# Rebalancing the Mamba scan across the Scalar, Vector and Pool engines: decay post-add, gating and layer-norm affine moved, tanh ring partly in PSUM, deeper lookahead

A Trainium2 kernel in raw Bass, reviewed for correctness before it was run.

## The reference

~~~python
import numpy as np
import jax
import jax.numpy as jnp
def _softmax(x, axis=-1):
    return jax.nn.softmax(x, axis=axis)
def _gelu(x):
    return jax.nn.gelu(x, approximate=True)
def _silu(x):
    return jax.nn.silu(x)
def _sigmoid(x):
    return jax.nn.sigmoid(x)
def _layernorm(x, axis=-1, eps=1e-05):
    m = jnp.mean(x, axis=axis, keepdims=True)
    v = jnp.var(x, axis=axis, keepdims=True)
    return (x - m) / jnp.sqrt(v + eps)
def _scatter_add(tgt, idx, src, axis=0):
    return tgt.at[idx].add(src)
def _segment_sum(src, seg, n):
    return jax.ops.segment_sum(src, seg, n)
kernel_name = 'mk_seq_preln_d1_jaxref_r4_d149d0'
def setup_inputs(seed: int=0):
    np.random.seed(seed)
    _w = jnp.asarray
    def _L0_attn_setup():
        import jax, jax.numpy as jnp
        import numpy as np
        from jax import lax
        D_MODEL = 256
        N_LAYERS = 4
        EXPAND = 2
        D_INNER = EXPAND * D_MODEL
        D_STATE = 16
        D_CONV = 4
        DT_RANK = (D_MODEL + 15) // 16
        BATCH = 2
        SEQ = 256
        LN_EPS = 1e-05
        def _layer_norm(x, w, b):
            mu = jnp.mean(x, axis=-1, keepdims=True)
            var = jnp.mean(jnp.square(x - mu), axis=-1, keepdims=True)
            return (x - mu) * lax.rsqrt(var + LN_EPS) * w + b
        def _selective_scan(u, delta, A, Bm, Cm, D_skip):
            b = u.shape[0]
            def step(h, inp):
                u_t, d_t, B_t, C_t = inp
                dA = jnp.exp(d_t[..., None] * A)
                h = h * dA + (d_t * u_t)[..., None] * B_t[:, None, :]
                y = jnp.einsum('bdn,bn->bd', h, C_t)
                return (h, y)
            h0 = jnp.zeros((b, u.shape[2], A.shape[1]), u.dtype)
            xs = (jnp.swapaxes(u, 0, 1), jnp.swapaxes(delta, 0, 1), jnp.swapaxes(Bm, 0, 1), jnp.swapaxes(Cm, 0, 1))
            _, ys = lax.scan(step, h0, xs)
            return jnp.swapaxes(ys, 0, 1) + u * D_skip
        def _mamba(x, in_w, cw, cb, xp_w, dt_w, dt_b, A_log, D_skip, out_w):
            L = x.shape[1]
            xz = jnp.einsum('bld,ed->ble', x, in_w)
            xs, z = jnp.split(xz, 2, axis=-1)
            xp = jnp.pad(xs, ((0, 0), (D_CONV - 1, 0), (0, 0)))
            xc = cb + sum((xp[:, k:k + L, :] * cw[:, k] for k in range(D_CONV)))
            xc = jax.nn.silu(xc)
            dbl = jnp.einsum('bld,ed->ble', xc, xp_w)
            dt, Bm, Cm = jnp.split(dbl, [DT_RANK, DT_RANK + D_STATE], axis=-1)
            delta = jax.nn.softplus(jnp.einsum('blr,dr->bld', dt, dt_w) + dt_b)
            A = -jnp.exp(A_log)
            y = _selective_scan(xc, delta, A, Bm, Cm, D_skip)
            y = y * jax.nn.silu(z)
            return jnp.einsum('bli,oi->blo', y, out_w)
        key = jax.random.key(seed)
        ks = jax.random.split(key, 10)
        s = 0.02
        x = jax.random.normal(ks[0], (BATCH, SEQ, D_MODEL), jnp.float32)
        in_proj_w = jax.random.normal(ks[1], (N_LAYERS, 2 * D_INNER, D_MODEL), jnp.float32) * s
        conv_w = jax.random.normal(ks[2], (N_LAYERS, D_INNER, D_CONV), jnp.float32) * 0.1
        conv_b = jnp.zeros((N_LAYERS, D_INNER), jnp.float32)
        x_proj_w = jax.random.normal(ks[3], (N_LAYERS, DT_RANK + 2 * D_STATE, D_INNER), jnp.float32) * s
        dt_proj_w = jax.random.normal(ks[4], (N_LAYERS, D_INNER, DT_RANK), jnp.float32) * s
        dt = jax.random.uniform(ks[5], (N_LAYERS, D_INNER), jnp.float32, 0.001, 0.1)
        dt_proj_b = dt + jnp.log(-jnp.expm1(-dt))
        A_log = jnp.broadcast_to(jnp.log(jnp.arange(1, D_STATE + 1, dtype=jnp.float32)), (N_LAYERS, D_INNER, D_STATE)).copy()
        D_skip = jnp.ones((N_LAYERS, D_INNER), jnp.float32)
        out_proj_w = jax.random.normal(ks[6], (N_LAYERS, D_MODEL, D_INNER), jnp.float32) * s
        ln_w = jnp.ones((N_LAYERS, D_MODEL), jnp.float32)
        ln_b = jnp.zeros((N_LAYERS, D_MODEL), jnp.float32)
        return {'x': x, 'in_proj_w': in_proj_w, 'conv_w': conv_w, 'conv_b': conv_b, 'x_proj_w': x_proj_w, 'dt_proj_w': dt_proj_w, 'dt_proj_b': dt_proj_b, 'A_log': A_log, 'D_skip': D_skip, 'out_proj_w': out_proj_w, 'ln_w': ln_w, 'ln_b': ln_b}
    _L0_attn_in = _L0_attn_setup()
    def _L0_ffn_setup():
        import jax, jax.numpy as jnp
        import numpy as np
        BLOCK = 16
        _GRID = jnp.array([0.0, 0.5, 1.0, 1.5, 2.0, 3.0, 4.0, 6.0], dtype=jnp.float32)
        _MID = jnp.array([0.25, 0.75, 1.25, 1.75, 2.5, 3.5, 5.0], dtype=jnp.float32)
        def fp4_quant_dequant(x):
            shape = x.shape
            xb = x.reshape(shape[:-1] + (shape[-1] // BLOCK, BLOCK))
            scale = jnp.max(jnp.abs(xb), axis=-1, keepdims=True) / 6.0
            scale = jnp.maximum(scale, jnp.float32(1e-12))
            xn = xb / scale
            idx = jnp.searchsorted(_MID, jnp.abs(xn))
            q = _GRID[idx] * jnp.sign(xn) * scale
            return q.reshape(shape)
        def fp4_linear(x, w):
            xq = fp4_quant_dequant(x)
            wq = fp4_quant_dequant(w)
            return jnp.einsum('bsk,nk->bsn', xq, wq)
        key = jax.random.key(seed)
        k1, k2, k3, k4 = jax.random.split(key, 4)
        H, I = (256, 704)
        x = jax.random.normal(k1, (4, 1024, H), dtype=jnp.float32)
        w_gate = jax.random.normal(k2, (I, H), dtype=jnp.float32) * 0.02
        w_up = jax.random.normal(k3, (I, H), dtype=jnp.float32) * 0.02
        w_down = jax.random.normal(k4, (H, I), dtype=jnp.float32) * 0.02
        return {'x': x, 'w_gate': w_gate, 'w_up': w_up, 'w_down': w_down}
    _L0_ffn_in = _L0_ffn_setup()
    _d = {'L0_attn_x': _L0_attn_in['x'], 'L0_attn_in_proj_w': _L0_attn_in['in_proj_w'], 'L0_attn_conv_w': _L0_attn_in['conv_w'], 'L0_attn_conv_b': _L0_attn_in['conv_b'], 'L0_attn_x_proj_w': _L0_attn_in['x_proj_w'], 'L0_attn_dt_proj_w': _L0_attn_in['dt_proj_w'], 'L0_attn_dt_proj_b': _L0_attn_in['dt_proj_b'], 'L0_attn_A_log': _L0_attn_in['A_log'], 'L0_attn_D_skip': _L0_attn_in['D_skip'], 'L0_attn_out_proj_w': _L0_attn_in['out_proj_w'], 'L0_attn_ln_w': _L0_attn_in['ln_w'], 'L0_attn_ln_b': _L0_attn_in['ln_b'], 'L0_ffn_w_gate': _L0_ffn_in['w_gate'], 'L0_ffn_w_up': _L0_ffn_in['w_up'], 'L0_ffn_w_down': _L0_ffn_in['w_down']}
    _x0 = _d['L0_attn_x']
    _d['L0_attn_x'] = jax.random.normal(jax.random.fold_in(jax.random.key(seed), 1), (4, 2048, 256), dtype=_x0.dtype)
    del _x0
    return _d
def reference(L0_attn_x, L0_attn_in_proj_w, L0_attn_conv_w, L0_attn_conv_b, L0_attn_x_proj_w, L0_attn_dt_proj_w, L0_attn_dt_proj_b, L0_attn_A_log, L0_attn_D_skip, L0_attn_out_proj_w, L0_attn_ln_w, L0_attn_ln_b, L0_ffn_w_gate, L0_ffn_w_up, L0_ffn_w_down):
    def _L0_attn_ref(x, in_proj_w, conv_w, conv_b, x_proj_w, dt_proj_w, dt_proj_b, A_log, D_skip, out_proj_w, ln_w, ln_b):
        import jax, jax.numpy as jnp
        import numpy as np
        from jax import lax
        D_MODEL = 256
        N_LAYERS = 4
        EXPAND = 2
        D_INNER = EXPAND * D_MODEL
        D_STATE = 16
        D_CONV = 4
        DT_RANK = (D_MODEL + 15) // 16
        BATCH = 2
        SEQ = 256
        LN_EPS = 1e-05
        def _layer_norm(x, w, b):
            mu = jnp.mean(x, axis=-1, keepdims=True)
            var = jnp.mean(jnp.square(x - mu), axis=-1, keepdims=True)
            return (x - mu) * lax.rsqrt(var + LN_EPS) * w + b
        def _selective_scan(u, delta, A, Bm, Cm, D_skip):
            b = u.shape[0]
            def step(h, inp):
                u_t, d_t, B_t, C_t = inp
                dA = jnp.exp(d_t[..., None] * A)
                h = h * dA + (d_t * u_t)[..., None] * B_t[:, None, :]
                y = jnp.einsum('bdn,bn->bd', h, C_t)
                return (h, y)
            h0 = jnp.zeros((b, u.shape[2], A.shape[1]), u.dtype)
            xs = (jnp.swapaxes(u, 0, 1), jnp.swapaxes(delta, 0, 1), jnp.swapaxes(Bm, 0, 1), jnp.swapaxes(Cm, 0, 1))
            _, ys = lax.scan(step, h0, xs)
            return jnp.swapaxes(ys, 0, 1) + u * D_skip
        def _mamba(x, in_w, cw, cb, xp_w, dt_w, dt_b, A_log, D_skip, out_w):
            L = x.shape[1]
            xz = jnp.einsum('bld,ed->ble', x, in_w)
            xs, z = jnp.split(xz, 2, axis=-1)
            xp = jnp.pad(xs, ((0, 0), (D_CONV - 1, 0), (0, 0)))
            xc = cb + sum((xp[:, k:k + L, :] * cw[:, k] for k in range(D_CONV)))
            xc = jax.nn.silu(xc)
            dbl = jnp.einsum('bld,ed->ble', xc, xp_w)
            dt, Bm, Cm = jnp.split(dbl, [DT_RANK, DT_RANK + D_STATE], axis=-1)
            delta = jax.nn.softplus(jnp.einsum('blr,dr->bld', dt, dt_w) + dt_b)
            A = -jnp.exp(A_log)
            y = _selective_scan(xc, delta, A, Bm, Cm, D_skip)
            y = y * jax.nn.silu(z)
            return jnp.einsum('bli,oi->blo', y, out_w)
        for i in range(N_LAYERS):
            y = _mamba(x, in_proj_w[i], conv_w[i], conv_b[i], x_proj_w[i], dt_proj_w[i], dt_proj_b[i], A_log[i], D_skip[i], out_proj_w[i])
            x = _layer_norm(y + x, ln_w[i], ln_b[i])
        return x
    def _L0_ffn_ref(x, w_gate, w_up, w_down):
        import jax, jax.numpy as jnp
        import numpy as np
        BLOCK = 16
        _GRID = jnp.array([0.0, 0.5, 1.0, 1.5, 2.0, 3.0, 4.0, 6.0], dtype=jnp.float32)
        _MID = jnp.array([0.25, 0.75, 1.25, 1.75, 2.5, 3.5, 5.0], dtype=jnp.float32)
        def fp4_quant_dequant(x):
            shape = x.shape
            xb = x.reshape(shape[:-1] + (shape[-1] // BLOCK, BLOCK))
            scale = jnp.max(jnp.abs(xb), axis=-1, keepdims=True) / 6.0
            scale = jnp.maximum(scale, jnp.float32(1e-12))
            xn = xb / scale
            idx = jnp.searchsorted(_MID, jnp.abs(xn))
            q = _GRID[idx] * jnp.sign(xn) * scale
            return q.reshape(shape)
        def fp4_linear(x, w):
            xq = fp4_quant_dequant(x)
            wq = fp4_quant_dequant(w)
            return jnp.einsum('bsk,nk->bsn', xq, wq)
        gate = fp4_linear(x, w_gate)
        y = fp4_linear(x, w_up)
        h = jax.nn.silu(gate) * y
        return fp4_linear(h, w_down)
    x = L0_attn_x
    x = x + _L0_attn_ref(_layernorm(x, axis=-1), L0_attn_in_proj_w, L0_attn_conv_w, L0_attn_conv_b, L0_attn_x_proj_w, L0_attn_dt_proj_w, L0_attn_dt_proj_b, L0_attn_A_log, L0_attn_D_skip, L0_attn_out_proj_w, L0_attn_ln_w, L0_attn_ln_b)
    x = x + _L0_ffn_ref(_layernorm(x, axis=-1), L0_ffn_w_gate, L0_ffn_w_up, L0_ffn_w_down)
    return x
_drawn_inputs = setup_inputs
def setup_inputs(seed=0):
    import zlib
    import numpy as np
    out = dict(_drawn_inputs(seed))
    spreads = {'L0_attn_conv_b': (0.0, 0.8),
     'L0_attn_D_skip': (1.0, 0.6),
     'L0_attn_ln_w': (1.0, 0.2),
     'L0_attn_ln_b': (0.0, 0.1)}
    factors = {'L0_attn_in_proj_w': 8.0,
     'L0_attn_conv_w': 8.0,
     'L0_attn_x_proj_w': 8.0,
     'L0_attn_dt_proj_w': 8.0,
     'L0_attn_dt_proj_b': 8.0,
     'L0_attn_A_log': 8.0,
     'L0_attn_out_proj_w': 8.0,
     'L0_ffn_w_gate': 4.019,
     'L0_ffn_w_up': 3.915,
     'L0_ffn_w_down': 3.896}
    for name, (base, spread) in spreads.items():
        noise = np.random.default_rng([zlib.crc32(name.encode()), seed]).standard_normal(out[name].shape)
        drawn = base * np.exp(spread * noise) if base else spread * noise
        out[name] = jnp.asarray(drawn.astype(out[name].dtype))
    for name, factor in factors.items():
        out[name] = (out[name] * factor).astype(out[name].dtype)
    return out
~~~

## The kernel before

This version passed the check below.

Parts that the change does not touch are left out, as marked.

~~~python
from contextlib import ExitStack
import concourse.bass as bass
from concourse import mybir
F32 = mybir.dt.float32
BF16 = mybir.dt.bfloat16
U32 = mybir.dt.uint32
ALU = mybir.AluOpType
ACT = mybir.ActivationFunctionType
AX_X = mybir.AxisListType.X
P = 128
T = 512
NT = T // P
EPS = 1e-5
ROUND = 1.5 * 2.0 ** 23
EXP_LN = "natural_log_exp_and_others"
EXP_TANH = "exp_and_others"
SILU_TANH = "silu_and_others"
SIGMOID = "sigmoid_and_others"
RING_DA = 8
RING_TH = 4
RING_H = 8
RING_BU = 2
RING_HC = 2
AHEAD_EXP = 5
AHEAD_DA = 2
AHEAD_B = 2
BEHIND_SUM = 3
def positive(count):
    return not isinstance(count, int) or count > 0
def newton_root(dve, step, base, ve, guess, tmp, root, done):
    dve.tensor_tensor(tmp, guess, guess, ALU.mult).then_inc(step, 1)
    dve.wait_ge(step, base + 1)
    dve.tensor_tensor(tmp, tmp, ve, ALU.mult).then_inc(step, 1)
    dve.wait_ge(step, base + 2)
    dve.tensor_scalar(tmp, tmp, -0.5, 1.5, ALU.mult, ALU.add).then_inc(step, 1)
    dve.wait_ge(step, base + 3)
    dve.tensor_tensor(root, tmp, guess, ALU.mult).then_inc(done, 1)
def mean_variance(dve, step, base, st, count, mean, diff, ve, done):
    dve.tensor_tensor(mean, st[:, :, 1], st[:, :, 4], ALU.add).then_inc(step, 1)
    dve.tensor_tensor(diff, st[:, :, 1], st[:, :, 4], ALU.subtract).then_inc(step, 1)
    dve.tensor_tensor(ve, st[:, :, 2], st[:, :, 5], ALU.add).then_inc(step, 1)
    dve.wait_ge(step, base + 3)
    dve.tensor_scalar(mean, mean, 0.5, None, ALU.mult).then_inc(step, 1)
    dve.scalar_tensor_tensor(diff, diff, 0.25, diff, ALU.mult, ALU.mult).then_inc(step, 1)
    dve.tensor_scalar(ve, ve, 1.0 / count, EPS, ALU.mult, ALU.add).then_inc(step, 1)
    dve.wait_ge(step, base + 6)
    dve.tensor_tensor(ve, ve, diff, ALU.add).then_inc(done, 1)
def normalise_input(nc, x, xbuf, CH, sem, x_stored):
    xv = x.rearrange("(c t p) d -> c p t d", t=NT, p=P)
    ov = xbuf.rearrange("(c t p) d -> c p t d", t=NT, p=P)
    D = x.shape[1]
    with ExitStack() as ctx:
        def sb(name, shape):
            return ctx.enter_context(nc.sbuf_tensor(name, shape, F32))
# ... lines 55 to 64 left out
        def _(sp):
            sp.dma_start(xt[:, 0], xv[0]).then_inc(loaded[0], 16)
            sp.dma_start(xt[:, 1], xv[1]).then_inc(loaded[1], 16)
            with sp.Fori(0, CH // 2) as i:
                for b in range(2):
                    sp.wait_ge(normed, 2 * i + b + 1)
                    sp.dma_start(ov[2 * i + b], xt[:, b]).then_inc(x_stored, 16)
                    sp.wait_ge(x_stored, 16 * (2 * i + b) + 16)
# ... lines 73 to 85 left out
        def _(dve):
            with dve.Fori(0, CH // 2) as i:
                for b in range(2):
# ... lines 89 to 97 left out
                    for t in range(NT):
                        ins = dve.tensor_scalar(xt[:, b, t], xt[:, b, t], mean[:, b, t:t + 1], root[:, t:t + 1],
                                                ALU.subtract, ALU.mult)
                    ins.then_inc(normed, 1)
def mamba_layers(nc, xbuf, w, NL, L, sem, x_stored):
    TOK, D = xbuf.shape
    CH = TOK // T
    CS = L // T
    TOT = NL * CH
    DI = w["inw"].shape[2] // 2 // (D // P)
    KD = D // P
    DB = DI // P
    NS = w["sel"].shape[1] // P
    R = w["dtw"].shape[1]
    NU = DB * NS
    NP = w["par"].shape[2]
    assert R == NS == 16 and TOT % 2 == 0 and TOT >= 4 and CH >= 4
    C_A, C_D, C_W, C_CB, C_DB, C_H = 0, NU, NU + DB, NU + 5 * DB, NU + 6 * DB, NU + 7 * DB
    xv = xbuf.rearrange("(c t p) d -> c p t d", t=NT, p=P)
    with ExitStack() as ctx:
        def sb(name, shape, dt=F32):
            return ctx.enter_context(nc.sbuf_tensor(name, shape, dt))
# ... lines 120 to 133 left out
        xs = sb("xs", [P, DB, T + 3])
        xc = sb("xc", [P, 2, DB, T])
        sz = sb("sz", [P, 2, DB, T])
        delta = sb("delta", [P, 2, DB, T])
        du = sb("du", [P, 2, DB, T])
        dtc = sb("dtc", [2 * NS, T])
        bsp = sb("bsp", [P, 2, T], BF16)
        below1, poly, log = (sb(n, [P, 2, T]) for n in ("below1", "poly", "log"))
        rest = poly[:, 1, :]
        c_all = sb("c_all", [P, NS, T])
        dA = sb("dA", [P, RING_DA, T])
        th = sb("th", [P, RING_TH, T])
        bu = sb("bu", [P, RING_BU, T])
        h = sb("h", [P, RING_H, T])
        hc = sb("hc", [P, RING_HC, T])
        carry = sb("carry", [P, NU])
        st, mean, diff = sb("stats", [P, NT, 6]), sb("mean", [P, NT]), sb("diff", [P, NT])
        ve, lnv, guess, tmp, root = (sb(n, [P, NT]) for n in ("ve", "lnv", "guess", "tmp", "root"))
        c_dram = nc.dram_tensor("c_dram", (2, NS, T), F32, kind="Internal").ap()
        def bank(name):
            return ctx.enter_context(nc.psum_tensor(name, [P, T], F32))
        B_all = [bank("B_all0"), bank("B_all1")]
        acc = [bank("acc0"), bank("acc1")]
        W = [bank("work0"), bank("work1")]
        consts = sem("consts")
        x_loaded, res_loaded = sem("x_loaded"), sem("res_loaded")
        pre_w, post_w = sem("pre_w"), sem("post_w")
        c_stored = sem("c_stored")
        c_loaded = [sem(f"c_loaded{k}") for k in range(4)]
        t_ready, xT_copied = sem("t_ready"), sem("xT_copied")
        xs_ready, xs_copied, tap, halo = (sem(n) for n in ("xs_ready", "xs_copied", "tap", "halo"))
        z_ready, z_done, xc_ready = sem("z_ready"), sem("z_done"), sem("xc_ready")
        p_ready, dtc_ready, b1_ready, rest1_ready, b2_ready, b_ready = (
            sem(n) for n in ("p_ready", "dtc_ready", "b1_ready", "rest1_ready", "b2_ready", "b_ready"))
# ... lines 168 to 189 left out
        def turns(eng, turn):
# ... lines 191 to 194 left out
            turn(TOT - 1, 1)
        def unit(g, par_, u):
            if u < 0:
                return None if isinstance(g, int) and g == 0 else (
# ... lines 199 to 202 left out
            return g, par_, u // NS, u % NS, NU * g + u
        def is_first(g):
            return isinstance(g, int) and g == 0
        def is_last(g):
            return isinstance(g, int) and g == TOT - 1
        @block.sync
        def _(sp):
# ... lines 210 to 225 left out
            def load_post(n, layer):
                layer = ready(layer)
                sp.dma_start(outw[:], w["outw"][layer]).then_inc(post_w, 16)
                sp.dma_start(lnw[:], w["lnw"][layer].partition_broadcast(P)).then_inc(post_w, 16)
                sp.dma_start(lnb[:], w["lnb"][layer].partition_broadcast(P)).then_inc(post_w, 16)
            def store_c(n, p_):
                sp.wait_ge(dtc_ready, n + 1)
                sp.dma_start(c_dram[p_], dtc[NS:2 * NS, :]).then_inc(c_stored, 16)
                sp.wait_ge(c_stored, 16 * (n + 1))
            def load_c(n, p_, k):
                if positive(NU * n - NS + 4 * k + 4):
                    sp.wait_ge(hc_ready, NU * n - NS + 4 * k + 4)
                sp.dma_start(c_all[:, 4 * k:4 * k + 4, :],
                             c_dram[p_, 4 * k:4 * k + 4].partition_broadcast(P)).then_inc(c_loaded[k], 16)
            def finish(n, layer_starts, layer):
                c = ready(n % CH)
                sp.wait_ge(x_stored, 16 * (CH + n))
                sp.dma_start(x_res[:], xv[c]).then_inc(res_loaded, 16)
                if layer_starts is True:
                    load_post(n, layer)
                elif layer_starts is not False:
                    with sp.If(layer_starts):
                        load_post(n, layer)
                sp.wait_ge(x_ready, n + 1)
                sp.dma_start(xv[c], x_res[:]).then_inc(x_stored, 16)
            for src, dst in ((w["par"], par[:]), (w["keep"], keep[:]), (w["sel"], dA[:, 0:NS * P // T, :].rearrange("p a t -> p (a t)")), (w["ident"], ident[:])):
                sp.dma_start(dst, src).then_inc(consts, 16)
# ... lines 253 to 273 left out
            finish(TOT - 1, False, NL - 1)
            sp.wait_ge(x_stored, 16 * (CH + TOT))
        @block.tensor
        def _(pe):
# ... lines 278 to 288 left out
            def sum_states(at):
# ... lines 290 to 292 left out
                if s == 0:
                    if positive(DB * n + q - 1):
                        pe.wait_ge(acc_read, DB * n + q - 1)
                pe.wait_ge(hc_ready, U + 1)
                pe.matmul(acc[q % 2][:], ident[:], hc[:, s % RING_HC, :], start=s == 0, stop=s == NS - 1,
                          skip_group_check=True).then_inc(summed, 1)
            def transpose_x(n, d):
                if d == 0:
# ... lines 301 to 306 left out
            def project_in(n, e, z):
                if z:
                    if e < 2:
                        pe.wait_ge(xs_copied, DB * n + 3 + e)
                    else:
                        pe.wait_ge(z_done, DB * n + e - 1)
                else:
                    if e == 0:
# ... lines 315 to 322 left out
                for k in range(KD):
                    ins = pe.matmul(W[e % 2][:], inw[:, k, z * DI + e * P:z * DI + (e + 1) * P], xT[:, k, :],
                                    start=k == 0, stop=k == KD - 1)
                ins.then_inc(z_ready if z else xs_ready, 1)
            def project_x(n, p_):
                pe.wait_ge(xc_ready, DB * (n + 1))
                pe.wait_ge(z_done, DB * n + 3)
                for k in range(DB):
                    ins = pe.matmul(W[0][:], xpw[:, k, :], xc[:, p_, k, :], start=k == 0, stop=k == DB - 1)
                ins.then_inc(p_ready, 1)
            def project_dt(n, e):
                if e == 0:
                    pe.wait_ge(dtc_ready, n + 1)
                    pe.wait_ge(z_done, DB * n + DB)
                elif e == 1:
                    pe.wait_ge(b1_ready, n + 1)
# ... lines 339 to 344 left out
            def project_out(n, p_, j):
                if j == 0:
                    pe.wait_ge(y_ready, DB * (n + 1))
                    pe.wait_ge(post_w, 48 * layer_of(n) + 48)
                for t in range(2 * j, 2 * j + 2):
                    for k in range(DB):
# ... lines 351 to 365 left out
            def turn(g, par_):
                nxt, other = g + 1, 1 - par_
                for u in range(NU):
# ... lines 369 to 373 left out
                    if not is_first(g):
                        if u in (8, 9):
                            if is_last(g):
                                pe.wait_ge(dt_read, DB * TOT)
                            else:
                                pe.wait_ge(xT_copied, KD * nxt + u - 7)
# ... lines 380 to 393 left out
            for j in range(2):
                if positive(2 * (TOT - 2) + j + 1):
                    pe.wait_ge(o_read, 2 * (TOT - 2) + j + 1)
                project_out(TOT - 1, 1, j)
        @block.scalar
        def _(act):
            def exp_tanh(at):
                if at is None:
                    return
                n, p_, q, s, U = at
                if s == 0:
                    act.wait_ge(delta_ready, DB * n + q + 1)
                if positive(U - RING_DA + 1):
                    act.wait_ge(scanned, U - RING_DA + 1)
                act.activation(dA[:, s % RING_DA, :], delta[:, p_, q, :], ACT.Exp,
                               scale=cur[:, p_, C_A + NS * q + s:C_A + NS * q + s + 1])
                if positive(U - RING_TH + 1):
                    act.wait_ge(refined, U - RING_TH + 1)
                act.activation(th[:, s % RING_TH, :], delta[:, p_, q, :], ACT.Tanh,
                               scale=cur[:, p_, C_H + NS * q + s:C_H + NS * q + s + 1]).then_inc(exp_ready, 1)
            def copy_xT(n, d):
                act.wait_ge(t_ready, KD * n + d + 1)
                if d == 0:
                    if positive(DB * n):
                        act.wait_ge(z_ready, DB * n)
                act.copy(xT[:, d, :], W[d][:]).then_inc(xT_copied, 1)
            def copy_xs(n, e):
                act.wait_ge(xs_ready, DB * n + e + 1)
                act.wait_ge(halo, DB * n + e + 2)
                act.copy(xs[:, e, 3:T + 3], W[e % 2][:]).then_inc(xs_copied, 1)
            def silu_z(n, p_, e):
                act.wait_ge(z_ready, DB * n + e + 1)
                if positive(2 * (n - 1)):
                    act.wait_ge(o_ready, 2 * (n - 1))
                act.activation(sz[:, p_, e, :], W[e % 2][:], ACT.Silu).then_inc(z_done, 1)
            def tanh_xc(n, p_, e):
                act.wait_ge(tap, 4 * (DB * n + e) + 4)
                if positive(NU * (n - 1)):
                    act.wait_ge(bu_ready, NU * (n - 1))
                act.activation(du[:, p_, e, :], xc[:, p_, e, :], ACT.Tanh).then_inc(tanh_ready, 1)
            def silus(n, p_):
                act.preload_act_table_set(SILU_TANH)
# ... lines 436 to 455 left out
            def delta_linear(n, p_, e):
# ... lines 457 to 463 left out
                act.activation(delta[:, p_, e, :], W[(e + 1) % 2][:], ACT.Abs, bias=bias)
                act.activation(du[:, p_, e, :], W[(e + 1) % 2][:], ACT.Relu, bias=bias).then_inc(dt_read, 1)
            def sigmoids(n, p_):
                act.preload_act_table_set(SIGMOID)
# ... lines 468 to 494 left out
            act.wait_ge(consts, 64)
            act.copy(sel[:].rearrange("p n m -> p (n m)"), dA[:, 0:NS * P // T, :].rearrange("p a t -> p (a t)")).then_inc(a_ready, 1)
            act.wait_ge(a_step, 4)
            act.activation(a_exp, a_rest, ACT.Exp, scale=0.25).then_inc(a_ready, 1)
# ... lines 499 to 506 left out
            copy_proj(0, 0)
            second_part(0, 0)
            for e in range(DB):
                delta_linear(0, 0, e)
            sigmoids(0, 0)
            for pair in range(DB // 2):
                delta_logs(0, 0, pair)
            for u in range(AHEAD_EXP):
                exp_tanh(unit(0, 0, u))
            def turn(g, par_):
                nxt, other = g + 1, 1 - par_
                for u in range(NU):
                    exp_tanh(unit(g, par_, u + AHEAD_EXP))
                    if not is_last(g):
                        if u in (4, 5):
                            copy_xT(nxt, u - 4)
                        if u in (14, 16, 18, 20):
                            copy_xs(nxt, (u - 14) // 2)
                        if u == 32:
                            silus(nxt, other)
                        if u == 38:
                            copy_proj(nxt, other)
                        if u == 40:
                            second_part(nxt, other)
                        if u in (41, 42, 44, 46):
                            if u == 41:
# ... lines 533 to 541 left out
            turns(act, turn)
            root_guess(TOT - 1)
        @block.gpsimd
        def _(pool):
            def times_c(n, q, s, U):
                if q == 0 and s % 4 == 0:
                    pool.wait_ge(c_loaded[s // 4], 16 * (n + 1))
                pool.wait_ge(scanned, U + 1)
                if positive(U - RING_HC + 1):
                    pool.wait_ge(summed, U - RING_HC + 1)
                pool.tensor_tensor(hc[:, s % RING_HC, :], h[:, s % RING_H, :], c_all[:, s, :],
                                   ALU.mult).then_inc(hc_ready, 1)
            def softplus(n, p_, e, k):
                b = e % 2
                if k == 0:
                    pool.wait_ge(rest_ready, DB * n + e + 1)
                    pool.tensor_tensor(log[:, b, :], below1[:, b, :], log[:, b, :], ALU.subtract).then_inc(log_ready, 1)
                if k == 1:
                    pool.wait_ge(larger_ready, DB * n + e + 1)
                    pool.tensor_tensor(delta[:, p_, e, :], poly[:, b, :], du[:, p_, e, :],
                                       ALU.add).then_inc(delta_ready, 1)
                if k == 2:
                    pool.wait_ge(delta_ready, DB * n + e + 1)
                    pool.wait_ge(xc_ready, DB * n + e + 1)
                    pool.tensor_tensor(du[:, p_, e, :], delta[:, p_, e, :], xc[:, p_, e, :],
                                       ALU.mult).then_inc(du_ready, 1)
            def turn(g, par_):
                for u in range(NU):
                    times_c(g, u // NS, u % NS, NU * g + u)
                    if not is_last(g):
                        for e in range(DB):
                            first = 52 + 5 * (e // 2) + e % 2
                            if u in (first, first + 2, first + 4):
                                softplus(g + 1, 1 - par_, e, (u - first) // 2)
            for e in range(DB):
                for k in range(3):
                    softplus(0, 0, e, k)
            turns(pool, turn)
        @block.vector
        def _(dve):
            def times_b(at):
                if at is None:
                    return
                n, p_, q, s, U = at
                if s == 0:
                    dve.wait_ge(du_ready, DB * n + q + 1)
                dve.wait_ge(bb_ready, U + 1)
                if positive(U - RING_BU + 1):
                    dve.wait_ge(scanned, U - RING_BU + 1)
                dve.tensor_tensor(bu[:, s % RING_BU, :], du[:, p_, q, :], B_all[s % 2][:], ALU.mult).then_inc(bu_ready, 1)
            def refine(at):
                if at is None:
                    return
                n, p_, q, s, U = at
                dve.wait_ge(exp_ready, U + 1)
                dve.scalar_tensor_tensor(dA[:, s % RING_DA, :], dA[:, s % RING_DA, :], 1.0, th[:, s % RING_TH, :],
                                         ALU.add, ALU.mult).then_inc(refined, 1)
            def plus_one(at):
                if at is None:
                    return
                n, p_, q, s, U = at
                dve.wait_ge(refined, U + 1)
                dve.tensor_scalar(dA[:, s % RING_DA, :], dA[:, s % RING_DA, :], 1.0, None, ALU.add).then_inc(da_ready, 1)
            def scan(n, q, s, U):
                dve.wait_ge(da_ready, U + 1)
                dve.wait_ge(bu_ready, U + 1)
                if positive(U - RING_H + 1):
                    dve.wait_ge(hc_ready, U - RING_H + 1)
                if s % 4 == 0:
                    if positive((NU // 4) * (n - 1) + (NS * q + s) // 4 + 1):
                        dve.wait_ge(carried, (NU // 4) * (n - 1) + (NS * q + s) // 4 + 1)
                start = 0.0 if is_first(n) else carry[:, NS * q + s:NS * q + s + 1]
                dve.tensor_tensor_scan(h[:, s % RING_H, :], dA[:, s % RING_DA, :], bu[:, s % RING_BU, :], start,
                                       ALU.mult, ALU.add).then_inc(scanned, 1)
            def keep_states(n, group, U):
                dve.wait_ge(scanned, U)
                s = 4 * group % RING_H
                dve.tensor_scalar(carry[:, 4 * group:4 * group + 4], h[:, s:s + 4, T - 1], keep[:, bass.ds(n + 1, 1)],
                                  None, ALU.mult).then_inc(carried, 1)
            def work_out_a():
                a_log = par[:, :, C_A:C_A + NU]
                dve.wait_ge(consts, 64)
                dve.tensor_scalar(a_k, a_log, 1.4426950408889634, ROUND, ALU.mult, ALU.add).then_inc(a_step, 1)
                dve.wait_ge(a_step, 1)
                dve.tensor_scalar(a_k, a_k, -ROUND, None, ALU.add).then_inc(a_step, 1)
                dve.wait_ge(a_step, 2)
                dve.scalar_tensor_tensor(a_rest, a_k, -0.693359375, a_log, ALU.mult, ALU.add).then_inc(a_step, 1)
                dve.wait_ge(a_step, 3)
                dve.scalar_tensor_tensor(a_rest, a_k, 2.12194440054690583e-4, a_rest, ALU.mult, ALU.add).then_inc(a_step, 1)
                dve.tensor_scalar(a_k, a_k, -126.0, 127.0, ALU.max, ALU.min).then_inc(a_step, 1)
                dve.wait_ge(a_step, 5)
                dve.tensor_scalar(a_k, a_k, 127.0 + 2.0 ** 23, None, ALU.add).then_inc(a_step, 1)
                dve.wait_ge(a_step, 6)
                dve.tensor_scalar(a_k.bitcast(U32), a_k.bitcast(U32), 23, None, ALU.logical_shift_left).then_inc(a_step, 1)
                dve.wait_ge(a_ready, 2)
                for i in range(2):
# ... lines 638 to 642 left out
            def take_params(n, p_):
                dve.tensor_copy(cur[:, p_:p_ + 1, :], par[:, bass.ds(n // CH, 1), :]).then_inc(cur_ready, 1)
            def conv_tap(n, p_, e, k):
                src, out = xs[:, e, k:k + T], xc[:, p_, e, :]
                weight = cur[:, p_, C_W + 4 * e + k:C_W + 4 * e + k + 1]
                if k == 0:
                    dve.wait_ge(xs_copied, DB * n + e + 1)
                    dve.wait_ge(halo, DB * n + e + 2)
                    bias = cur[:, p_, C_CB + e:C_CB + e + 1]
                    dve.tensor_scalar(out, src, weight, bias, ALU.mult, ALU.add).then_inc(tap, 1)
                    return
                if positive(4 * (DB * n + e) + k):
                    dve.wait_ge(tap, 4 * (DB * n + e) + k)
                dve.scalar_tensor_tensor(out, src, weight, out, ALU.mult, ALU.add).then_inc(tap, 1)
                if k == 3:
                    dve.tensor_scalar(xs[:, e, 0:3], xs[:, e, T:T + 3], keep[:, bass.ds(n + 1, 1)], None,
# ... lines 659 to 670 left out
            def silu_xc(n, p_, e):
                dve.wait_ge(tanh_ready, DB * n + e + 1)
                dve.scalar_tensor_tensor(xc[:, p_, e, :], du[:, p_, e, :], 1.0, xc[:, p_, e, :],
                                         ALU.add, ALU.mult).then_inc(xc_ready, 1)
            def softplus(n, p_, e, k):
                b = e % 2
                s = delta[:, p_, e, :]
                if k == 0:
                    dve.wait_ge(sigmoid_ready, DB * n + e + 1)
                    if positive(DB * n + e - 1):
                        dve.wait_ge(log_ready, DB * n + e - 1)
                    dve.tensor_scalar(below1[:, b, :], s, -1.0, 1.0, ALU.mult, ALU.add).then_inc(below1_ready, 1)
                if k == 1:
                    dve.wait_ge(ln_done, DB * n + e + 1)
                    dve.scalar_tensor_tensor(below1[:, b, :], below1[:, b, :], -1.0, s, ALU.add, ALU.add).then_inc(rest_ready, 1)
                    dve.wait_ge(square_ready, DB * n + e + 1)
                    dve.scalar_tensor_tensor(poly[:, b, :], poly[:, b, :], 13 / 16, s, ALU.add, ALU.mult).then_inc(poly_ready, 1)
                if k == 2:
                    dve.wait_ge(poly_ready, DB * n + e + 1)
                    dve.wait_ge(log_ready, DB * n + e + 1)
                    dve.tensor_tensor(poly[:, b, :], poly[:, b, :], log[:, b, :], ALU.max).then_inc(larger_ready, 1)
            def gate(n, p_, q, k):
                if k == 0:
                    dve.wait_ge(summed, NU * n + NS * (q + 1))
                    dve.wait_ge(z_done, DB * (n + 1))
                    dve.scalar_tensor_tensor(xc[:, p_, q, :], xc[:, p_, q, :], cur[:, p_, C_D + q:C_D + q + 1],
                                             acc[q % 2][:], ALU.mult, ALU.add).then_inc(acc_read, 1)
                else:
                    dve.wait_ge(acc_read, DB * n + q + 1)
                    dve.tensor_tensor(sz[:, p_, q, :], sz[:, p_, q, :], xc[:, p_, q, :], ALU.mult).then_inc(y_ready, 1)
            def finish(n, k):
                if k in (0, 1):
                    dve.wait_ge(o_ready, 2 * n + k + 1)
                    if k == 0:
                        dve.wait_ge(res_loaded, 16 * (n + 1))
                    half = x_res[:, 2 * k:2 * k + 2, :]
                    dve.tensor_tensor(half, W[k][:].rearrange("p (t d) -> p t d", t=2), half,
                                      ALU.add).then_inc(o_read, 1)
                if k == 2:
                    dve.wait_ge(o_read, 2 * n + 2)
                    for t in range(NT):
                        ins = dve.bn_stats(st[:, t], x_res[:, t])
                    ins.then_inc(stats, 1)
                if k == 3:
                    dve.wait_ge(stats, n + 1)
                    mean_variance(dve, means, 6 * n, st, D, mean[:], diff[:], ve[:], var_ready)
                if k == 5:
                    dve.wait_ge(guess_ready, n + 1)
                    newton_root(dve, newton, 3 * n, ve[:], guess[:], tmp[:], root[:], root_done)
                if k == 6:
                    dve.wait_ge(root_done, n + 1)
                    for t in range(NT):
                        ins = dve.tensor_scalar(x_res[:, t], x_res[:, t], mean[:, t:t + 1], root[:, t:t + 1],
                                                ALU.subtract, ALU.mult)
                    ins.then_inc(normed, 1)
                if k == 7:
                    dve.wait_ge(normed, n + 1)
                    dve.wait_ge(post_w, 48 * (n // CH) + 48)
                    dve.tensor_tensor(x_res[:], x_res[:], lnw[:].unsqueeze(1).to_broadcast([P, NT, D]), ALU.mult).then_inc(weighted, 1)
                if k == 8:
                    dve.wait_ge(weighted, n + 1)
                    dve.tensor_tensor(x_res[:], x_res[:], lnb[:].unsqueeze(1).to_broadcast([P, NT, D]), ALU.add).then_inc(x_ready, 1)
            dve.memset(root3_4[:], 3 ** 0.5 / 4).then_inc(halo, 1)
            for e in range(DB):
                dve.memset(xs[:, e, 0:3], 0.0).then_inc(halo, 1)
            work_out_a()
            dve.wait_ge(a_ready, 3)
            take_params(0, 0)
            dve.wait_ge(cur_ready, 1)
            for e in range(DB):
                for k in range(4):
                    conv_tap(0, 0, e, k)
            for e in range(DB):
                silu_xc(0, 0, e)
            first_rest(0, 0)
            third_part(0, 0)
            for e in range(DB):
                for k in range(3):
                    softplus(0, 0, e, k)
            times_b(unit(0, 0, 0))
            for u in range(AHEAD_DA):
                refine(unit(0, 0, u))
            for u in range(AHEAD_DA - 1):
                plus_one(unit(0, 0, u))
            def turn(g, par_):
                nxt, other = g + 1, 1 - par_
                for u in range(NU):
                    U = NU * g + u
                    plus_one(unit(g, par_, u + AHEAD_DA - 1))
                    times_b(unit(g, par_, u + 1))
                    refine(unit(g, par_, u + AHEAD_DA))
                    if u % 4 == 0 and u > 0:
                        keep_states(g, u // 4 - 1, U)
                    elif u == 0 and not is_first(g):
                        keep_states(g - 1, NU // 4 - 1, U)
                    scan(g, u // NS, u % NS, U)
                    for q in range(DB - 1):
                        if u in (NS * q + NS + 5, NS * q + NS + 6):
                            gate(g, par_, q, u - (NS * q + NS + 5))
                    if not is_first(g):
                        if u in (5, 6):
                            gate(g - 1, other, DB - 1, u - 5)
                        if 11 <= u <= 15:
                            finish(g - 1, u - 11)
                        if 17 <= u <= 20:
                            finish(g - 1, u - 12)
                    if not is_last(g):
                        if u == 7:
                            take_params(nxt, other)
                        if u == 8:
                            dve.wait_ge(cur_ready, nxt + 1)
                        if 16 <= u < 32:
                            conv_tap(nxt, other, (u - 16) // 4, (u - 16) % 4)
                        if 33 <= u < 37:
                            silu_xc(nxt, other, u - 33)
                        if u == 39:
                            first_rest(nxt, other)
                        if u == 41:
                            third_part(nxt, other)
                        for e in range(DB):
                            first = 49 + 5 * (e // 2) + e % 2
                            if u in (first, first + 2, first + 4):
                                softplus(nxt, other, e, (u - first) // 2)
            turns(dve, turn)
            gate(TOT - 1, 1, DB - 1, 0)
            gate(TOT - 1, 1, DB - 1, 1)
            for k in range(9):
                finish(TOT - 1, k)
MAGIC = 1.5 * 2.0 ** 22
class Fp4:
    def __init__(self, name, width, ring, sb, sem):
        self.ring, self.blocks = ring, width // 16
        self.amax, self.scale, self.nudged, self.rec = (sb(f"{name}_{n}", [P, ring, self.blocks])
                                                        for n in ("amax", "scale", "nudged", "rec"))
        self.xn, self.ex, self.q = (sb(f"{name}_{n}", [P, ring, width]) for n in ("xn", "ex", "q"))
        (self.maxed, self.scaled, self.nudge_done, self.rec_ready, self.xn_ready, self.ex_ready, self.magic_ready,
# ... lines 807 to 813 left out
    def scales(self, dve, i, b, src):
# ... lines 815 to 820 left out
        dve.wait_ge(self.scaled, i + 1)
        dve.tensor_scalar(self.nudged[:, b], self.scale[:, b], 1.0 + 2.0 ** -21, None, ALU.mult).then_inc(self.nudge_done, 1)
        dve.wait_ge(self.nudge_done, i + 1)
        dve.reciprocal(self.rec[:, b], self.nudged[:, b]).then_inc(self.rec_ready, 1)
# ... lines 825 to 832 left out
    def magic(self, act, i, b, minus_magic):
        act.wait_ge(self.ex_ready, i + 1)
        act.activation(self.ex[:, b], self.ex[:, b], ACT.Relu, bias=minus_magic, scale=MAGIC).then_inc(self.magic_ready, 1)
    def shift(self, dve, i, b):
        dve.wait_ge(self.magic_ready, i + 1)
        dve.scalar_tensor_tensor(self.q[:, b], self.ex[:, b], MAGIC, self.xn[:, b], ALU.add, ALU.add).then_inc(self.shifted, 1)
    def unshift(self, dve, i, b):
        dve.wait_ge(self.shifted, i + 1)
# ... lines 841 to 846 left out
def fp4_ffn(nc, x, xbuf, out, w, sem):
    TOK, D = x.shape
    CH = TOK // T
    KD = D // P
    GT = w["wgu"].shape[0] // 2
    IN = w["wd"].shape[1]
    HALF = IN // 2
    LAST = IN - (GT - 1) * P
    DT = D // P
    GP, DP = 2 * GT // NT, DT
# ... lines 857 to 859 left out
    with ExitStack() as ctx:
        def sb(name, shape, dt=F32):
            return ctx.enter_context(nc.sbuf_tensor("f_" + name, shape, dt))
        def ps(name, shape):
            return ctx.enter_context(nc.psum_tensor("f_" + name, shape, F32))
# ... lines 865 to 895 left out
        S = {n: sem("f_" + n) for n in names}
# ... lines 897 to 899 left out
        def turns(eng, turn):
# ... lines 901 to 904 left out
            turn(CH - 1, 1)
        def is_first(g):
            return isinstance(g, int) and g == 0
        def is_last(g):
# ... lines 909 to 1092 left out
        def _(pool):
            def add_x2(n, b):
                if positive(16 * (n - b) + 32):
                    pool.wait_ge(in_loaded[b], 16 * (n - b) + 32)
                pool.tensor_tensor(xa[:, b], xa[:, b], xm[:, b], ALU.add).then_inc(S["x2_ready"], 1)
            for i in range(GP):
                qa.divide(pool, i, 0, wgu_in[:, i])
# ... lines 1100 to 1134 left out
        def _(dve):
            def normalise(n, b, k):
# ... lines 1137 to 1143 left out
                else:
# ... lines 1145 to 1148 left out
                    for t in range(NT):
                        ins = dve.tensor_scalar(xn[:, t], xa[:, b, t], mean[:, t:t + 1], root[:, t:t + 1],
                                                ALU.subtract, ALU.mult)
                    ins.then_inc(S["normed"], 1)
                    dve.wait_ge(S["normed"], n + 1)
                    qa.scales(dve, GP + n, 0, xn[:].rearrange("p t d -> p (t d)"))
            def round_x(n):
# ... lines 1156 to 1176 left out
            def add_residual(tt, tau, g_of):
                dve.wait_ge(S["down_done"], tau + 1)
                dve.wait_ge(S["x2_kept"], g_of + 1)
                dve.wait_ge(res_stored[tt], 16 * g_of + 16)
                dve.tensor_tensor(res[:, tt], down[:, 0:D], x2[:, tt], ALU.add).then_inc(S["res_ready"], 1)
            def turn(g, par_):
                nxt, other = g + 1, 1 - par_
# ... lines 1184 to 1220 left out
def whole_layer(nc, aps, out, NL, L):
    TOK, D = out.shape
    with ExitStack() as ctx:
        def sem(name):
            return ctx.enter_context(nc.semaphore(name))
        xbuf = nc.dram_tensor("xbuf", (TOK, D), F32, kind="Internal").ap()
# ... lines 1227 to 1230 left out
def mamba_arrays(inputs, NL, TOK, L):
# ... lines 1232 to 1238 left out
    DI, NS = w("A_log").shape[1:]
    R = xpw.shape[1] - 2 * NS
    DB = DI // P
# ... lines 1242 to 1276 left out
def kernel(**inputs):
# ... lines 1278 to 1281 left out
    B, L, D = x.shape
    NL = inputs["L0_attn_A_log"].shape[0]
# ... lines 1284 to 1286 left out
    for name, a in arrays.items():
        in_map[f"in_{name}"] = a
        aps[name] = nc.dram_tensor(f"in_{name}", a.shape, mybir.dt.from_np(a.dtype), kind="ExternalInput").ap()
    out = nc.dram_tensor("out_x", (B * L, D), F32, kind="ExternalOutput").ap()
# ... lines 1291 to 1294 left out
~~~

## The change

The Vector engine carries most of the per-state work, so this version takes three jobs off it. The final "+1" of the refined decay becomes a Scalar `ACT.Copy` with a bias, and the gate product and the layer-norm weight and bias go to Pool. Two of the four tanh slots move into the two free PSUM banks, and the SBUF this releases pays for a four-deep `hc` ring. The lookaheads grow to six units for exp/tanh and four for the refinement, which leaves room for the extra cross-engine hop.

~~~diff
--- before.py
+++ after.py
@@ -19,11 +19,11 @@
 RING_DA = 8
 RING_TH = 4
 RING_H = 8
 RING_BU = 2
-RING_HC = 2
-AHEAD_EXP = 5
-AHEAD_DA = 2
+RING_HC = 4
+AHEAD_EXP = 6
+AHEAD_DA = 4
 AHEAD_B = 2
 BEHIND_SUM = 3
 def positive(count):
     return not isinstance(count, int) or count > 0
@@ -141,9 +141,9 @@
         below1, poly, log = (sb(n, [P, 2, T]) for n in ("below1", "poly", "log"))
         rest = poly[:, 1, :]
         c_all = sb("c_all", [P, NS, T])
         dA = sb("dA", [P, RING_DA, T])
-        th = sb("th", [P, RING_TH, T])
+        th_sb = sb("th", [P, 2, T])
         bu = sb("bu", [P, RING_BU, T])
         h = sb("h", [P, RING_H, T])
         hc = sb("hc", [P, RING_HC, T])
         carry = sb("carry", [P, NU])
@@ -154,8 +154,9 @@
             return ctx.enter_context(nc.psum_tensor(name, [P, T], F32))
         B_all = [bank("B_all0"), bank("B_all1")]
         acc = [bank("acc0"), bank("acc1")]
         W = [bank("work0"), bank("work1")]
+        th = [bank("th0")[:], bank("th1")[:], th_sb[:, 0, :], th_sb[:, 1, :]]
         consts = sem("consts")
         x_loaded, res_loaded = sem("x_loaded"), sem("res_loaded")
         pre_w, post_w = sem("pre_w"), sem("post_w")
         c_stored = sem("c_stored")
@@ -408,10 +409,16 @@
                 act.activation(dA[:, s % RING_DA, :], delta[:, p_, q, :], ACT.Exp,
                                scale=cur[:, p_, C_A + NS * q + s:C_A + NS * q + s + 1])
                 if positive(U - RING_TH + 1):
                     act.wait_ge(refined, U - RING_TH + 1)
-                act.activation(th[:, s % RING_TH, :], delta[:, p_, q, :], ACT.Tanh,
+                act.activation(th[s % RING_TH], delta[:, p_, q, :], ACT.Tanh,
                                scale=cur[:, p_, C_H + NS * q + s:C_H + NS * q + s + 1]).then_inc(exp_ready, 1)
+            def plus_one(at):
+                if at is None:
+                    return
+                n, p_, q, s, U = at
+                act.wait_ge(refined, U + 1)
+                act.activation(dA[:, s % RING_DA, :], dA[:, s % RING_DA, :], ACT.Copy, bias=1.0).then_inc(da_ready, 1)
             def copy_xT(n, d):
                 act.wait_ge(t_ready, KD * n + d + 1)
                 if d == 0:
                     if positive(DB * n):
@@ -512,11 +519,14 @@
             for pair in range(DB // 2):
                 delta_logs(0, 0, pair)
             for u in range(AHEAD_EXP):
                 exp_tanh(unit(0, 0, u))
+            for u in range(AHEAD_DA - 1):
+                plus_one(unit(0, 0, u))
             def turn(g, par_):
                 nxt, other = g + 1, 1 - par_
                 for u in range(NU):
+                    plus_one(unit(g, par_, u + AHEAD_DA - 1))
                     exp_tanh(unit(g, par_, u + AHEAD_EXP))
                     if not is_last(g):
                         if u in (4, 5):
                             copy_xT(nxt, u - 4)
@@ -550,18 +560,31 @@
                 if positive(U - RING_HC + 1):
                     pool.wait_ge(summed, U - RING_HC + 1)
                 pool.tensor_tensor(hc[:, s % RING_HC, :], h[:, s % RING_H, :], c_all[:, s, :],
                                    ALU.mult).then_inc(hc_ready, 1)
+            def gate(n, p_, q):
+                pool.wait_ge(acc_read, DB * n + q + 1)
+                pool.tensor_tensor(sz[:, p_, q, :], sz[:, p_, q, :], xc[:, p_, q, :], ALU.mult).then_inc(y_ready, 1)
+            def finish(n, k):
+                if k == 0:
+                    pool.wait_ge(normed, n + 1)
+                    pool.wait_ge(post_w, 48 * (n // CH) + 48)
+                    pool.tensor_tensor(x_res[:], x_res[:], lnw[:].unsqueeze(1).to_broadcast([P, NT, D]),
+                                       ALU.mult).then_inc(weighted, 1)
+                else:
+                    pool.wait_ge(weighted, n + 1)
+                    pool.tensor_tensor(x_res[:], x_res[:], lnb[:].unsqueeze(1).to_broadcast([P, NT, D]),
+                                       ALU.add).then_inc(x_ready, 1)
             def softplus(n, p_, e, k):
                 b = e % 2
                 if k == 0:
                     pool.wait_ge(rest_ready, DB * n + e + 1)
                     pool.tensor_tensor(log[:, b, :], below1[:, b, :], log[:, b, :], ALU.subtract).then_inc(log_ready, 1)
-                if k == 1:
+                if k == 2:
                     pool.wait_ge(larger_ready, DB * n + e + 1)
                     pool.tensor_tensor(delta[:, p_, e, :], poly[:, b, :], du[:, p_, e, :],
                                        ALU.add).then_inc(delta_ready, 1)
-                if k == 2:
+                if k == 3:
                     pool.wait_ge(delta_ready, DB * n + e + 1)
                     pool.wait_ge(xc_ready, DB * n + e + 1)
                     pool.tensor_tensor(du[:, p_, e, :], delta[:, p_, e, :], xc[:, p_, e, :],
                                        ALU.mult).then_inc(du_ready, 1)
@@ -570,14 +593,25 @@
                     times_c(g, u // NS, u % NS, NU * g + u)
                     if not is_last(g):
                         for e in range(DB):
                             first = 52 + 5 * (e // 2) + e % 2
-                            if u in (first, first + 2, first + 4):
-                                softplus(g + 1, 1 - par_, e, (u - first) // 2)
+                            if first <= u < first + 4:
+                                softplus(g + 1, 1 - par_, e, u - first)
+                    for q in range(DB - 1):
+                        if u == NS * q + NS + 6:
+                            gate(g, par_, q)
+                    if not is_first(g):
+                        if u == 6:
+                            gate(g - 1, 1 - par_, DB - 1)
+                        if u in (20, 22):
+                            finish(g - 1, (u - 20) // 2)
             for e in range(DB):
-                for k in range(3):
+                for k in range(4):
                     softplus(0, 0, e, k)
             turns(pool, turn)
+            gate(TOT - 1, 1, DB - 1)
+            for k in range(2):
+                finish(TOT - 1, k)
         @block.vector
         def _(dve):
             def times_b(at):
                 if at is None:
@@ -593,16 +627,10 @@
                 if at is None:
                     return
                 n, p_, q, s, U = at
                 dve.wait_ge(exp_ready, U + 1)
-                dve.scalar_tensor_tensor(dA[:, s % RING_DA, :], dA[:, s % RING_DA, :], 1.0, th[:, s % RING_TH, :],
+                dve.scalar_tensor_tensor(dA[:, s % RING_DA, :], dA[:, s % RING_DA, :], 1.0, th[s % RING_TH],
                                          ALU.add, ALU.mult).then_inc(refined, 1)
-            def plus_one(at):
-                if at is None:
-                    return
-                n, p_, q, s, U = at
-                dve.wait_ge(refined, U + 1)
-                dve.tensor_scalar(dA[:, s % RING_DA, :], dA[:, s % RING_DA, :], 1.0, None, ALU.add).then_inc(da_ready, 1)
             def scan(n, q, s, U):
                 dve.wait_ge(da_ready, U + 1)
                 dve.wait_ge(bu_ready, U + 1)
                 if positive(U - RING_H + 1):
@@ -688,17 +716,13 @@
                 if k == 2:
                     dve.wait_ge(poly_ready, DB * n + e + 1)
                     dve.wait_ge(log_ready, DB * n + e + 1)
                     dve.tensor_tensor(poly[:, b, :], poly[:, b, :], log[:, b, :], ALU.max).then_inc(larger_ready, 1)
-            def gate(n, p_, q, k):
-                if k == 0:
-                    dve.wait_ge(summed, NU * n + NS * (q + 1))
-                    dve.wait_ge(z_done, DB * (n + 1))
-                    dve.scalar_tensor_tensor(xc[:, p_, q, :], xc[:, p_, q, :], cur[:, p_, C_D + q:C_D + q + 1],
-                                             acc[q % 2][:], ALU.mult, ALU.add).then_inc(acc_read, 1)
-                else:
-                    dve.wait_ge(acc_read, DB * n + q + 1)
-                    dve.tensor_tensor(sz[:, p_, q, :], sz[:, p_, q, :], xc[:, p_, q, :], ALU.mult).then_inc(y_ready, 1)
+            def gate(n, p_, q):
+                dve.wait_ge(summed, NU * n + NS * (q + 1))
+                dve.wait_ge(z_done, DB * (n + 1))
+                dve.scalar_tensor_tensor(xc[:, p_, q, :], xc[:, p_, q, :], cur[:, p_, C_D + q:C_D + q + 1],
+                                         acc[q % 2][:], ALU.mult, ALU.add).then_inc(acc_read, 1)
             def finish(n, k):
                 if k in (0, 1):
                     dve.wait_ge(o_ready, 2 * n + k + 1)
                     if k == 0:
@@ -722,15 +746,8 @@
                     for t in range(NT):
                         ins = dve.tensor_scalar(x_res[:, t], x_res[:, t], mean[:, t:t + 1], root[:, t:t + 1],
                                                 ALU.subtract, ALU.mult)
                     ins.then_inc(normed, 1)
-                if k == 7:
-                    dve.wait_ge(normed, n + 1)
-                    dve.wait_ge(post_w, 48 * (n // CH) + 48)
-                    dve.tensor_tensor(x_res[:], x_res[:], lnw[:].unsqueeze(1).to_broadcast([P, NT, D]), ALU.mult).then_inc(weighted, 1)
-                if k == 8:
-                    dve.wait_ge(weighted, n + 1)
-                    dve.tensor_tensor(x_res[:], x_res[:], lnb[:].unsqueeze(1).to_broadcast([P, NT, D]), ALU.add).then_inc(x_ready, 1)
             dve.memset(root3_4[:], 3 ** 0.5 / 4).then_inc(halo, 1)
             for e in range(DB):
                 dve.memset(xs[:, e, 0:3], 0.0).then_inc(halo, 1)
             work_out_a()
@@ -749,31 +766,28 @@
                     softplus(0, 0, e, k)
             times_b(unit(0, 0, 0))
             for u in range(AHEAD_DA):
                 refine(unit(0, 0, u))
-            for u in range(AHEAD_DA - 1):
-                plus_one(unit(0, 0, u))
             def turn(g, par_):
                 nxt, other = g + 1, 1 - par_
                 for u in range(NU):
                     U = NU * g + u
-                    plus_one(unit(g, par_, u + AHEAD_DA - 1))
                     times_b(unit(g, par_, u + 1))
                     refine(unit(g, par_, u + AHEAD_DA))
                     if u % 4 == 0 and u > 0:
                         keep_states(g, u // 4 - 1, U)
                     elif u == 0 and not is_first(g):
                         keep_states(g - 1, NU // 4 - 1, U)
                     scan(g, u // NS, u % NS, U)
                     for q in range(DB - 1):
-                        if u in (NS * q + NS + 5, NS * q + NS + 6):
-                            gate(g, par_, q, u - (NS * q + NS + 5))
+                        if u == NS * q + NS + 5:
+                            gate(g, par_, q)
                     if not is_first(g):
-                        if u in (5, 6):
-                            gate(g - 1, other, DB - 1, u - 5)
+                        if u == 5:
+                            gate(g - 1, other, DB - 1)
                         if 11 <= u <= 15:
                             finish(g - 1, u - 11)
-                        if 17 <= u <= 20:
+                        if 17 <= u <= 18:
                             finish(g - 1, u - 12)
                     if not is_last(g):
                         if u == 7:
                             take_params(nxt, other)
@@ -791,11 +805,10 @@
                             first = 49 + 5 * (e // 2) + e % 2
                             if u in (first, first + 2, first + 4):
                                 softplus(nxt, other, e, (u - first) // 2)
             turns(dve, turn)
-            gate(TOT - 1, 1, DB - 1, 0)
-            gate(TOT - 1, 1, DB - 1, 1)
-            for k in range(9):
+            gate(TOT - 1, 1, DB - 1)
+            for k in range(7):
                 finish(TOT - 1, k)
 MAGIC = 1.5 * 2.0 ** 22
 class Fp4:
     def __init__(self, name, width, ring, sb, sem):
~~~

## The check

The check is the build for the chip, then a run in the instruction-level simulator with its race detector on. The run must end, and the outputs must be finite and agree with the reference within bounds. The ways it can end:

A. it passes
B. a data race: two accesses to the same memory (SBUF, PSUM or DRAM) that nothing orders, a PSUM bank conflict among them
C. a semaphore race: a wait that different increments can meet, or an increment or clear that is not ordered with a wait and can change what the wait sees
D. deadlock or hang: instructions wait on each other for ever, whether the build finds the cycle, the simulator stops, or the run times out
E. NaN or inf turns up in an output or on the way
F. wrong values: finite, but they differ from the reference by more than the check allows
G. a read of memory that was never written or still holds another tile's data, or an access out of bounds
H. the build refuses the kernel: no space, an operand or instruction that the hardware rules do not allow, or a check of the builder such as low-precision accumulation
I. the chip stops the program with an error

## The review, before the run

Numbers used: NU = 64 units per chunk, NS = 16, DB = 4, CH = 16, TOT = 64.

**Space.** PSUM holds B_all×2, acc×2, work×2 and th×2, each [128, 512] fp32. That is exactly eight 2 KiB banks. In SBUF `th` loses 4 KiB per partition and `hc` gains 4 KiB, so the net is zero.

**th ring.** Tanh of unit U waits `refined >= U-3`, so unit U-4 has left the slot. `refine` waits `exp_ready >= U+1`. Scalar and Vector therefore never hold the same th bank at once. `refine` has a single PSUM input. 16 % 4 = 0, so slots stay aligned across q.

**dA ring.** The order is exp (ACT), refine (DVE, `exp_ready`), plus_one (ACT, `refined >= U+1`), scan (DVE, `da_ready >= U+1`). The slot is rewritten only after `scanned >= U-7`. Every hop has a semaphore, and `da_ready` has one producer.

**Lookahead and deadlock.** This place deserves the least trust.
- ACT turn u starts with `plus_one(U+3)`, which needs DVE's refine of turn u-1. Its `exp_tanh(U+6)` needs scan U-2.
- DVE turn u needs `exp_tanh(U+4)` from ACT turn u-2 and `plus_one(U)` from ACT turn u-3.
- DVE turn u thus needs ACT's side work through turn u-3, where u-4 was enough before. A new cycle would need ACT side work at turn v that depends on DVE turn v+3.
- Visible pairs are safe: silus at 32 needs taps by 31, and the second part at 40 should need the first rest at 39. The logs need `below1` from DVE turns 50 and 55, and their placement is in lines not shown; a cycle would need them at turns 47 or 52.
- Prologue: units 4 and 5 wait for `refined` 1 and 2. DVE refines 0..3 unconditionally, and plus_one 0..2 follows.
- Chunk edge: ACT turn 58 waits `delta_ready`, which Pool gives at turn 54 from DVE turn 53. This closes.

**hc ring.** Pool waits `summed >= U-3`, and PE indexes with the same `RING_HC`.

**Gate on Pool.** `acc_read` orders xc, and it carries `z_done` transitively for sz. PE waits `y_ready` before it reads sz.
- The new hazard is Pool reading xc while DVE later rewrites it in `conv_tap(n+2)` at turn n+1, u ≥ 16. DVE's `finish(n, 0)` at u = 11 waits `o_ready`, which PE gives only after `y_ready >= DB*(n+1)`. Closed.
- Pool's gates at 22, 38 and 54 follow times_c of the same turn, so DVE turns 21, 37 and 53 are already past. Nothing Pool waits for lies behind Pool.
- Only SBUF operands moved. The acc read stays on DVE, which matters because the Trainium skill's PSUM page says GpSimd cannot touch PSUM.

**Layer-norm affine on Pool.** Turn 20 waits `normed` (DVE turn 18) and `post_w`; turn 22 waits `weighted`. Sync stores after `x_ready` and reloads x_res, lnw and lnb only after `x_stored`. Closed. The tail runs gate then k = 0, 1, and DVE's tail runs k = 0..6.

**Softplus respacing.** Delta stays at 54, 55, 59, 60, and du moves to 55, 56, 60, 61.
- At u = 60, du of e = 2 now precedes delta of e = 3, so `du_ready` no longer covers the last read of `poly[:, 1]`.
- DVE reuses that buffer as `rest` at u = 39 of the next turn. Scan 39 has by then waited `hc_ready` for unit 31, a later Pool instruction. Still ordered, by Pool's in-order completion.

**Copy with bias 1.0.** The Trainium skill's ScalarE page defines an ACTIVATE as func(scale·in + bias) and lists copy in every table set, so no table switch appears and the fp32 add is kept. Residual risk is the builder's handling of a float bias here.

**Hidden lines.** `th` is now a list, so an unseen use as `th[:, ...]` would fail at build. No visible line does this.

Chances: A 80, B 5, C 1, D 5, E 1, F 2, G 1, H 4, I 1.

Forecast: A

## The result

The version passed the check.

## Why

The version passed, so each moved job kept an order that the check accepts. No run with a part left out is shown, so the explanation below rests on the code. The numbers are NU = 64, NS = 16 and DB = 4.

**Tanh slots in PSUM.** Scalar writes slot U % 4 after `act.wait_ge(refined, U - RING_TH + 1)`, which means unit U-4 has been refined. Vector reads after `dve.wait_ge(exp_ready, U + 1)`. The two engines never hold `th0` or `th1` together. Without the first wait, a new tanh could overwrite a slot still unread, in the same bank that Vector is reading (not run). Eight banks are used and eight exist.

**The decay's extra hop.** The chain is exp, refine, add one, scan, with `refined` and then `da_ready` between engines. `da_ready` still has a single producer. The slot takes its next unit only after `act.wait_ge(scanned, U - RING_DA + 1)`.

**No cycle between Scalar and Vector.**
- On Scalar at turn u, `plus_one` takes unit U+3, which Vector refines in turn u-1. So for the decay steps Scalar needs Vector's side work only through turn u-2. The version before had the same reach, through exp/tanh of U+5 and `refined`.
- On Vector at turn u, `refine` takes unit U+4, which Scalar made in turn u-2. So Vector needs Scalar's side work through turn u-3, where u-4 was enough before.

For the decay steps only one direction tightened, and by one turn. The prologues match: Vector refines units 0 to 3 without needing any decay that Scalar finishes, while Scalar's units 4 and 5 wait for `refined` 1 and 2.

**The gate product on Pool.** Pool takes gate q at turn `NS * q + NS + 6`. Vector's half at 21, 37 or 53 lies one turn earlier, and Pool's `times_c` of the same turn already needs a later scan. An early placement would hang. For q = 0 at Pool turn 12, Pool would wait for `acc_read`. Vector's half needs `summed` to cover unit 15, whose `times_c` stands behind the blocked gate (not run).

For the last gate there is an upper limit as well. Vector's `finish` at u = 11 needs `o_ready`, which needs Pool's gate. That gate stands at Pool turn 6, and `times_c(6)` needs no scan later than scan 6.

**Buffers behind the gate.** `xc` is rewritten by taps from u = 16, after Vector has waited for `o_ready` at u = 11. After its gate `sz` is rewritten by `silu_z`, which first does `act.wait_ge(o_ready, 2 * (n - 1))`. Both sit behind `y_ready`. The accumulator read stayed on Vector, since Pool cannot read PSUM.

**The layer-norm tail.** `normed`, `weighted` and `x_ready` form one chain. Sync stores after `x_ready`, and reloads `x_res`, `lnw` and `lnb` only after `x_stored`.

**The earlier `du`.** Pool now writes `du` of e = 2 at turn 60 before `delta` of e = 3 in the same turn. By u = 39 of the next turn, Vector has waited only for e = 2's `du_ready`. Scan 39 has also waited for `hc_ready` of unit 31, a later Pool instruction, and that covers the last read of `poly[:, 1]`.

**Not settled.** Parts of `unit`, of `turns` and of PE's turn, and the turns of the logarithms and `root_guess`, are left out. The pass says they fit but not with how much slack. It also shows no timing and no error margin.

## On a chip

A simulator pass leaves open whether the rebalancing saves time. The Trainium skill's "ScalarE: Activation LUTs" page gives a measured exp error of up to 165 ULP on inputs in [1, 2), and nothing shown gives the margin of this check or any timing. By the code, the new PSUM traffic between Scalar and Vector is ordered by `refined` and `exp_ready`.

## The review in hindsight

The forecast was right. The deciding step was the lookahead count: "DVE turn u thus needs ACT's side work through turn u-3, where u-4 was enough before", followed by setting the visible pairs against it. The bank count and the `xc` chain through `o_ready` closed the other two main risks.

There are two gaps. The count compared only one direction with the version before. A cycle needs both, and the visible `plus_one` and `refined` lines show that the reach of Scalar's decay steps into Vector's side work stayed at u-2. Stating that would have reduced the open risk to a single turn on one side.

"Nothing Pool waits for lies behind Pool" was counted for the gates at 22, 38 and 54, but not for the last gate, and no limits were given. The visible lines give outer limits, which PE's left-out lines could narrow: gate 0 not before Pool turn 15, because `summed` must cover unit 15, and the last gate not after turn 11, because of `finish` on Vector. The code sits at 22 and 6.

The `du_ready` remark is correct, but it does not say why the value for e = 3 gives no cover: Vector waits for that one only at turn 47.

## What to carry to other kernels

When a step moves to another engine in a software-pipelined loop, write down for each engine how many turns back it needs the other, in both directions, and compare with the distances before the move. Then find the earliest and latest turn at which the moved step can stand without waiting for something behind itself. When two steps on one engine change order, look for buffers that were protected only by the later step's semaphore, and name the wait that protects them now. Before giving a step to Pool, check that none of its operands is in PSUM.
